# A change to a kernel

A Trainium2 kernel in Tile for eight cores. Each change is traced through the code before it is run; then its result is given, and at the end why.

## The inputs

From the reference program:

~~~python
kernel_name = 'mk_flamingo_gated_d1_seqx_r4_f0c29f'
~~~

The reference program's inputs, by name, type and shape, before any split over the cores:

~~~text
x: bfloat16 [64, 128, 512]
ctx_2048: bfloat16 [64, 128, 512]
g_xattn: bfloat16 [1]
g_ffn: bfloat16 [1]
L0_xattn_Wh: bfloat16 [4, 128, 128]
L0_xattn_wg_w: bfloat16 [512, 512]
L0_xattn_wo_w: bfloat16 [512, 512]
L0_xattn_gn_gamma: bfloat16 [512]
L0_xattn_gn_beta: bfloat16 [512]
L0_ffn_gate_w: bfloat16 [1408, 512]
L0_ffn_up_w: bfloat16 [1408, 512]
L0_ffn_down_w: bfloat16 [512, 1408]
L0_ffn_gate_s: bfloat16 [1408]
L0_ffn_up_s: bfloat16 [1408]
L0_ffn_down_s: bfloat16 [512]
~~~

## The kernel

This version passes the check below.

~~~python
import contextlib
import numpy as np
import ml_dtypes
from concourse import mybir
BF = mybir.dt.bfloat16
F32 = mybir.dt.float32
ALU = mybir.AluOpType
ACT = mybir.ActivationFunctionType
G8 = [list(range(8))]
NB = 8
H = 4
NJ = 11
FS = 704
def input_shard_spec():
    r = ("core_a", "core_b", "hbm")
    return {
        "x": (r, None, None),
        "ctx_2048": (r, None, None),
        "L0_ffn_gate_w": (r, None),
        "L0_ffn_up_w": (r, None),
        "L0_ffn_down_w": (r, None),
        "L0_ffn_gate_s": (r,),
        "L0_ffn_up_s": (r,),
        "L0_ffn_down_s": (r,),
    }
def _decay_T():
    gam = 1.0 - 2.0 ** (-5.0 - np.arange(H, dtype=np.float64))
    idx = np.arange(128, dtype=np.float64)
    expo = idx[None, :] - idx[:, None]
    d = np.where(expo[None] <= 0, gam[:, None, None] ** np.minimum(expo[None], 0.0), 0.0)
    dn = d / np.sqrt(d.sum(axis=-1))[:, None, :]
    dn = dn / np.sqrt(128.0)
    return np.ascontiguousarray(dn.transpose(2, 0, 1).reshape(128, H * 128)).astype(np.float32)
LAT = 0.3
class Buf:
    def __init__(self, pool, make):
        self.pool, self.make, self.t = pool, make, None
        self.users = 0
    def __call__(self):
        if self.t is None:
            self.t = self.make()
        return self.t
class Plan:
    def __init__(self):
        self.ops, self.writers, self.free = [], {}, {}
    def pool(self, name, n):
        self.free[name] = n
    def add(self, eng, dur, fn, r=(), w=(), prio=0.0, bufs=(), lag=0.0):
        deps = set()
        for t in r:
            deps.update(self.writers.get(t, ()))
        i = len(self.ops)
        for t in w:
            self.writers.setdefault(t, []).append(i)
        for b in bufs:
            b.users += 1
        self.ops.append((eng, dur, fn, sorted(deps), prio, list(bufs), lag))
        return i
    def emit(self):
        n = len(self.ops)
        finish, owned, left = {}, set(), {}
        for op in self.ops:
            for b in op[5]:
                left[b] = b.users
        waiting = set(range(n))
        busy, running, order, t = {}, [], [], 0.0
        releases = []
        while waiting or running:
            for e in [e for e in running if e[0] <= t + 1e-9]:
                running.remove(e)
                for b in self.ops[e[1]][5]:
                    left[b] -= 1
                    if left[b] == 0:
                        releases.append((t + LAT, b.pool))
            for x in [x for x in releases if x[0] <= t + 1e-9]:
                releases.remove(x)
                self.free[x[1]] += 1
            nxt = [e[0] for e in running] + [x[0] for x in releases]
            ready = []
            for i in waiting:
                eng, dur, fn, deps, prio, bufs, lag = self.ops[i]
                at, ok = 0.0, True
                for d in deps:
                    if d not in finish:
                        ok = False
                        break
                    f = finish[d] + (0.02 if self.ops[d][0] == eng else LAT)
                    at = max(at, f)
                if not ok:
                    continue
                if at > t + 1e-9:
                    nxt.append(at)
                    continue
                ready.append((prio, i))
            ready.sort()
            for prio, i in ready:
                eng, dur, fn, deps, _, bufs, lag = self.ops[i]
                if busy.get(eng, 0.0) > t + 1e-9:
                    nxt.append(busy[eng])
                    continue
                need = {}
                for b in bufs:
                    if b not in owned:
                        need[b.pool] = need.get(b.pool, 0) + 1
                if any(self.free[p] < c for p, c in need.items()):
                    continue
                for b in bufs:
                    if b not in owned:
                        owned.add(b)
                        self.free[b.pool] -= 1
                busy[eng] = t + dur
                finish[i] = t + dur + lag
                running.append((t + dur + lag, i))
                nxt += [t + dur, t + dur + lag]
                waiting.discard(i)
                order.append(i)
            nxt = [x for x in nxt if x > t + 1e-9]
            if not nxt:
                assert not waiting, "no progress"
                break
            t = min(nxt)
        self.times = (finish, order)
        for i in order:
            self.ops[i][2]()
def kernel(tc, ins, outs):
    nc = tc.nc
    out = outs[0]
    pe, dve, act, pool_e = nc.tensor, nc.vector, nc.scalar, nc.gpsimd
    ET = mybir.EngineType
    pl = Plan()
    add = pl.add
    ident_d = nc.inline_tensor(np.eye(128, dtype=np.float32).astype(ml_dtypes.bfloat16), name="ident_c")
    decay_d = nc.inline_tensor(_decay_T(), name="decay_c")
    with tc.sbuf_pool(name="sb", bufs=1) as P, tc.sbuf_pool(name="wk", bufs=2) as WK, \
            tc.psum_pool(name="psa", bufs=4) as PS, tc.psum_pool(name="psf", bufs=4) as PSF, \
            contextlib.ExitStack() as stack:
        pl.pool("ps", 4)
        pl.pool("pf", 4)
        def ps_buf(dt=F32):
            return Buf("ps", lambda: PS.tile([128, 512 if dt == F32 else 1024], dt, name="ps", tag="ps"))
        def pf_buf(dt=F32):
            return Buf("pf", lambda: PSF.tile([128, 512 if dt == F32 else 1024], dt, name="pf", tag="pf"))
        def wk_buf(shape, dt, tag, bufs):
            pl.free.setdefault(tag, bufs)
            return Buf(tag, lambda: WK.tile(shape, dt, name=tag, tag=tag, bufs=bufs))
        ident = P.tile([128, 128], BF, name="ident")
        X = P.tile([128, NB, 512], BF, name="X")
        C = P.tile([128, NB, 512], BF, name="C", tag="cv")
        wh = P.tile([128, H, 128], BF, name="wh")
        x_in, c_in = ins["x"], ins["ctx_2048"]
        nload = [0]
        def load(dst, src, kb, tok):
            nload[0] += 1
            add("SP", 0.06 + kb / 330.0, lambda: nc.sync.dma_start(out=dst, in_=src), w=[tok], prio=nload[0], lag=2.0)
        load(X[:, 0, :], x_in[0], 131, ("X", 0))
        load(C[:, 0, :], c_in[0], 131, ("C", 0))
        load(ident[:], ident_d[:, :], 33, "ident")
        load(wh[:], ins["L0_xattn_Wh"].rearrange("h d e -> d h e"), 131, "wh")
        for b in range(1, NB):
            load(X[:, b, :], x_in[b], 131, ("X", b))
            load(C[:, b, :], c_in[b], 131, ("C", b))
        decay = P.tile([128, H * 128], F32, name="decay")
        wg = P.tile([128, 4, 512], BF, name="wg")
        wo = P.tile([128, 4, 512], BF, name="wo")
        gw, uw, dw = ins["L0_ffn_gate_w"], ins["L0_ffn_up_w"], ins["L0_ffn_down_w"]
        gn = P.tile([128, 2, 512], BF, name="gn")
        un = P.tile([128, 2, 512], BF, name="un")
        dn = P.tile([64, 1408], BF, name="dn")
        gsc = P.tile([128, 2], BF, name="gsc")
        usc = P.tile([128, 2], BF, name="usc")
        dsc = P.tile([64, 1], BF, name="dsc")
        load(decay[:], decay_d[:, :], 262, "decay")
        for w, (src, t, s, ts) in enumerate(((gw, gn, ins["L0_ffn_gate_s"], gsc), (uw, un, ins["L0_ffn_up_s"], usc))):
            load(t[:, 0, :], src[0:128, :], 131, ("wn", w))
            load(t[:48, 1, :], src[128:176, :], 50, ("wn", w))
            load(ts[:, 0:1], s[0:128].unsqueeze(1), 5, ("wn", w))
            load(ts[:48, 1:2], s[128:176].unsqueeze(1), 5, ("wn", w))
            if w == 0:
                load(wg[:], ins["L0_xattn_wg_w"].rearrange("(k p) e -> p k e", p=128), 524, "wg")
        load(dn[:], dw[:, :], 180, ("wn", 2))
        load(dsc[:], ins["L0_ffn_down_s"][0:64].unsqueeze(1), 5, ("wn", 2))
        gb = P.tile([8, 128], BF, name="gb")
        load(gb[0:4, :], ins["L0_xattn_gn_gamma"].rearrange("(k p) -> k p", p=128), 5, "gb")
        load(gb[4:8, :], ins["L0_xattn_gn_beta"].rearrange("(k p) -> k p", p=128), 5, "gb")
        tg0 = P.tile([128, 2], BF, name="tg0")
        load(tg0[:, 0:1], ins["g_xattn"][:].partition_broadcast(128), 5, "tg0")
        load(tg0[:, 1:2], ins["g_ffn"][:].partition_broadcast(128), 5, "tg0")
        load(wo[:], ins["L0_xattn_wo_w"].rearrange("(k p) e -> p k e", p=128), 524, "wo")
        nhalf = P.tile([128, 8], F32, name="nhalf")
        warm = P.tile([128, 1], F32, name="warm")
        tg = P.tile([128, 2], F32, name="tg")
        add("POOL", 0.1, lambda: pool_e.memset(nhalf[:], -0.5), w=["nhalf"], prio=-100)
        add("ACT", 1.5, lambda: act.activation(warm[:], nhalf[:, 0:1], ACT.Silu), r=["nhalf"], prio=-100)
        recv = P.tile([128, 8, 64], BF, name="recv")
        AT = P.tile([128, H * 128], BF, name="AT")
        walls = [P.tile([128, 8, FS], BF, name="wall%d" % w) for w in range(3)]
        part = P.tile([128, H * 128], BF, name="part")
        stack.enter_context(tc.manual_schedule(engines={ET.PE, ET.DVE, ET.Activation, ET.Pool, ET.SP}))
        ccs = contextlib.ExitStack()
        cc0 = ccs.enter_context(tc.collective(
            replica_groups=G8, shared_outs=[recv[:], AT[:]] + [w[:] for w in walls], sems=5))
        def copy(eng, dst, src):
            return act.copy(dst, src) if eng == "ACT" else dve.tensor_copy(dst, src)
        whT = P.tile([128, H, 128], BF, name="whT")
        G = P.tile([128, H, 128], BF, name="G")
        tpw, gps = ps_buf(BF), ps_buf()
        def f():
            for h in range(H):
                pe.transpose(tpw()[:, h * 128:(h + 1) * 128], wh[:, h, :], ident[:])
        add("PE", 0.5, f, r=["wh", "ident"], w=["tpw"], prio=-50, bufs=[tpw])
        add("ACT", 0.5, lambda: act.copy(whT[:].rearrange("p h d -> p (h d)"), tpw()[:, 0:512]), r=["tpw"], w=["whT"], prio=-50, bufs=[tpw])
        def f():
            for h in range(H):
                pe.matmul(gps()[:, h * 128:(h + 1) * 128], whT[:, h, :], whT[:, h, :], start=True, stop=True)
        add("PE", 0.5, f, r=["whT"], w=["gps"], prio=-50, bufs=[gps])
        add("ACT", 0.5, lambda: act.copy(G[:].rearrange("p h d -> p (h d)"), gps()[:]), r=["gps"], w=["G"], prio=-50, bufs=[gps])
        def ln_ops(key, src, toks, eps, prio, bufs=()):
            mv = P.tile([128, 2], F32, name="mv_%s_%d" % key)
            rr = P.tile([128, 1], F32, name="rr_%s_%d" % key)
            def f():
                st = WK.tile([128, 6], F32, name="st", tag="st", bufs=2)
                vv = WK.tile([128, 1], F32, name="vv", tag="vv", bufs=3)
                dve.bn_stats(st[:], src())
                dve.bn_aggr(mv[:], st[:])
                dve.tensor_scalar(vv[:], mv[:, 1:2], eps, None, op0=ALU.add)
                hold[key] = vv
            add("DVE", 0.85, f, r=toks, w=[("mv",) + key], prio=prio, bufs=bufs)
            add("POOL", 0.6, lambda: pool_e.tensor_tensor(rr[:], hold[key][:], nhalf[:, 0:1], ALU.pow),
                r=[("mv",) + key, "nhalf"], w=[("rr",) + key], prio=prio)
            return mv, rr
        hold = {}
        xnT = P.tile([128, 4, NB, 128], BF, name="xnT")
        kT = P.tile([128, 4, NB, 128], BF, name="kT")
        kgT = P.tile([128, NB, H, 128], BF, name="kgT", tag="xg")
        sc = pf_buf()
        V = None
        sb_V = {}
        def get_V():
            if "V" not in sb_V:
                sb_V["V"] = P.tile([128, NB, 512], BF, name="V", tag="cv")
            return sb_V["V"]
        WT = P.tile([128, 4, NB * 128], BF, name="WT")
        for b in range(NB):
            def cchain(b=b):
                tpc, pkg = ps_buf(BF), ps_buf()
                def f():
                    for k in range(4):
                        pe.transpose(tpc()[:, k * 128:(k + 1) * 128], C[:, b, k * 128:(k + 1) * 128], ident[:])
                add("PE", 0.25, f, r=[("C", b), "ident"], w=[("tpc", b), "Cdone"], prio=b, bufs=[tpc])
                add("ACT", 0.48, lambda: act.copy(kT[:, :, b, :], tpc()[:, 0:512].rearrange("p (k s) -> p k s", k=4)),
                    r=[("tpc", b)], w=[("kT", b)], prio=b, bufs=[tpc])
                def f():
                    for h in range(H):
                        pe.matmul(pkg()[:, h * 128:(h + 1) * 128], G[:, h, :], kT[:, h, b, :], start=True, stop=True)
                add("PE", 0.25, f, r=[("kT", b), "G"], w=[("pkg", b)], prio=b, bufs=[pkg])
                add("ACT", 0.5, lambda: act.copy(kgT[:, b].rearrange("p h s -> p (h s)"), pkg()[:]),
                    r=[("pkg", b)], w=[("kgT", b)], prio=b, bufs=[pkg])
            def xchain(b=b):
                mv, rr = ln_ops(("l1", b), lambda: X[:, b, :], [("X", b)], 1e-5, b)
                xn, tpx = wk_buf([128, 512], BF, "xn", 2), ps_buf(BF)
                add("DVE", 0.33, lambda: dve.tensor_scalar(xn()[:], X[:, b, :], mv[:, 0:1], rr[:], op0=ALU.subtract, op1=ALU.mult),
                    r=[("rr", "l1", b)], w=[("xn", b)], prio=b - 0.5, bufs=[xn])
                def f():
                    for k in range(4):
                        pe.transpose(tpx()[:, k * 128:(k + 1) * 128], xn()[:, k * 128:(k + 1) * 128], ident[:])
                add("PE", 0.25, f, r=[("xn", b), "ident"], w=[("tpx", b)], prio=b - 0.5, bufs=[xn, tpx])
                add("DVE", 0.32, lambda: dve.tensor_copy(xnT[:, :, b, :], tpx()[:, 0:512].rearrange("p (k s) -> p k s", k=4)),
                    r=[("tpx", b)], w=[("xnT", b)], prio=b - 0.5, bufs=[tpx])
                def f():
                    for h in range(H):
                        pe.matmul(sc()[:, h * 128:(h + 1) * 128], kgT[:, b, h, :], xnT[:, h, b, :],
                                  start=(b == 0 and h == 0), stop=(b == NB - 1), skip_group_check=True)
                add("PE", 0.25, f, r=[("kgT", b), ("xnT", b), "sc"], w=["sc"], prio=b - 0.5, bufs=[sc])
            xchain()
            cchain()
        add("DVE", 0.65, lambda: dve.tensor_tensor(part[:], sc()[:], decay[:], ALU.mult), r=["sc", "decay"], w=["part", "kgdone"], prio=-20, bufs=[sc])
        def bcast(dst, src, sem, **kw):
            n = cc0.remote_dma_broadcast_einops(dst, src, remote_sem=cc0.sems[sem], **kw)
            cc0.wait_inc(cc0.sems[sem], n, acquire=[dst])
        add("POOL", 0.3, lambda: bcast(recv[:], part[:], 0, rearrange="R p (S c) -> S p R c", sizes={"c": 64}),
            r=["part"], w=["recv"], prio=-20, lag=1.1)
        pa = ps_buf()
        Ab = P.tile([128, 64], BF, name="Ab")
        Am = P.tile([128, 64], BF, name="Am")
        def f():
            for r in range(8):
                pe.matmul(pa()[:, 0:64], ident[:], recv[:, r, :], start=(r == 0), stop=(r == 7))
        add("PE", 0.3, f, r=["recv"], w=["pa"], prio=-20, bufs=[pa])
        add("ACT", 0.25, lambda: act.activation(Ab[:], pa()[:, 0:64], ACT.Abs), r=["pa"], w=["Ab"], prio=-20, bufs=[pa])
        add("DVE", 0.1, lambda: dve.tensor_scalar(Am[:], Ab[:], 1.0, None, op0=ALU.max), r=["Ab"], w=["Am"], prio=-20)
        add("POOL", 0.3, lambda: bcast(AT[:].rearrange("p (r c) -> p r c", r=8), Am[:], 1, repeat="R p c -> S p R c"),
            r=["Am"], w=["AT", "ATs"], prio=-20, lag=1.1)
        wst = [P.tile([128, FS], BF, name="wst%d" % w) for w in range(3)]
        dps = P.tile([64, 1408], BF, name="dps")
        net = ["ATs"]
        def share(w, prio):
            def f():
                bcast(walls[w][:], wst[w][:], 2 + w, repeat="R p f -> S p R f")
            prev = "ATs" if w == 0 else ("trig", w - 1)
            add("POOL", 0.3, f, r=[("wst", w), prev], w=[("trig", w)], prio=-19 + 0.1 * w)
            add("NET", 4.4, lambda: None, r=[("trig", w)], w=[("wall", w)], prio=w)
        for w, t, ts in ((0, gn, gsc), (1, un, usc)):
            def prep(w=w, t=t, ts=ts):
                sct, tp = wk_buf([128, 2, 512], BF, "wsc", 2), ps_buf(BF)
                def f():
                    dve.tensor_scalar(sct()[:, 0, :], t[:, 0, :], ts[:, 0:1], None, op0=ALU.mult)
                    dve.tensor_scalar(sct()[:48, 1, :], t[:48, 1, :], ts[:48, 1:2], None, op0=ALU.mult)
                add("DVE", 0.65, f, r=[("wn", w)], w=[("wsc", w)], prio=8.2 + w, bufs=[sct])
                def f():
                    tv = tp()[:, 0:FS].rearrange("p (k c) -> p k c", k=4)
                    for k in range(4):
                        pe.transpose(tv[:, k, 0:128], sct()[:, 0, k * 128:(k + 1) * 128], ident[:])
                        pe.transpose(tv[:, k, 128:176], sct()[:48, 1, k * 128:(k + 1) * 128], ident[:48, :48])
                add("PE", 0.5, f, r=[("wsc", w)], w=[("wtp", w)], prio=8.2 + w, bufs=[sct, tp])
                add("ACT", 0.7, lambda: act.copy(wst[w][:], tp()[:, 0:FS]), r=[("wtp", w)], w=[("wst", w)], prio=8.2 + w, bufs=[tp])
            prep()
            share(w, 0)
        def f():
            dnv = dn[:].rearrange("p (r c) -> p r c", r=8)
            dve.tensor_scalar(dps[:, 0:1024].rearrange("p (r c) -> p r c", r=8), dnv[:, :, 0:128], dsc[:, 0:1], None, op0=ALU.mult)
            dve.tensor_scalar(dps[:, 1024:1408].rearrange("p (r c) -> p r c", r=8), dnv[:, :, 128:176], dsc[:, 0:1], None, op0=ALU.mult)
        add("DVE", 1.0, f, r=[("wn", 2)], w=[("wsc", 2)], prio=10.2)
        tpd = ps_buf(BF)
        def f():
            for j in range(NJ):
                pe.transpose(tpd()[:, j * 64:(j + 1) * 64], dps[:, j * 128:(j + 1) * 128], ident[:64, :64])
        add("PE", 0.6, f, r=[("wsc", 2)], w=[("wtp", 2)], prio=10.2, bufs=[tpd])
        add("ACT", 0.7, lambda: act.copy(wst[2][:], tpd()[:, 0:FS]), r=[("wtp", 2)], w=[("wst", 2)], prio=10.2, bufs=[tpd])
        share(2, 0)
        tpg = ps_buf(BF)
        gbT = P.tile([128, 8], F32, name="gbT")
        add("PE", 0.1, lambda: pe.transpose(tpg()[:, 0:8], gb[:], ident[:8, :8]), r=["gb", "ident"], w=["tpg"], prio=11, bufs=[tpg])
        add("DVE", 0.1, lambda: dve.tensor_copy(gbT[:], tpg()[:, 0:8]), r=["tpg"], w=["gbT"], prio=11, bufs=[tpg])
        add("ACT", 0.25, lambda: act.activation(tg[:], tg0[:], ACT.Tanh), r=["tg0"], w=["tg"], prio=11)
        for b in range(NB):
            def vchain(b=b):
                pv = pf_buf()
                e = "ACT" if b % 2 else "DVE"
                def f():
                    for h in range(H):
                        pe.matmul(pv()[:, h * 128:(h + 1) * 128], kT[:, h, b, :], wh[:, h, :], start=True, stop=True)
                add("PE", 0.25, f, r=[("kT", b), "Cdone"], w=[("pv", b)], prio=8.1 + 0.5 * b, bufs=[pv])
                add(e, 0.6, lambda: copy(e, get_V()[:, b, :], pv()[:]), r=[("pv", b)], w=[("V", b)], prio=8.1 + 0.5 * b, bufs=[pv])
            vchain()
        for q in range(2):
            for e in range(4):
                def wchain(q=q, e=e):
                    pw = pf_buf()
                    def f():
                        for k in range(4):
                            pe.matmul(pw()[:], wg[:, k, e * 128:(e + 1) * 128], xnT[:, k, 4 * q:4 * q + 4, :], start=(k == 0), stop=(k == 3))
                    add("PE", 1.0, f, r=["wg"] + [("xnT", 4 * q + i) for i in range(4)], w=[("pw", q, e)], prio=10 + 4 * q, bufs=[pw])
                    add("ACT", 0.5, lambda: act.activation(WT[:, e, q * 512:(q + 1) * 512], pw()[:], ACT.Relu),
                        r=[("pw", q, e)], w=[("WT", q)], prio=10 + 4 * q, bufs=[pw])
                wchain()
        lf = P.tile([128, 2, 4, 8, 48], BF, name="lf")
        for w in range(2):
            def lchain(w=w):
                def f():
                    dve.tensor_copy(lf[:, w], walls[w][:].rearrange("p r (k c) -> p k r c", k=4)[:, :, :, 128:176])
                add("DVE", 0.9, f, r=[("wall", w)], w=[("lf", w)], prio=18)
            lchain()
        def w_block(w, k, j):
            if j < 8:
                return walls[w][:, j, k * 176:k * 176 + 128]
            q = 128 * (j - 8)
            return lf[:, w, k, :, :].rearrange("p r c -> p (r c)")[:, q:q + 128]
        x1 = P.tile([128, NB, 512], F32, name="x1")
        sb_x = {}
        def get_xn2T():
            if 0 not in sb_x:
                sb_x[0] = P.tile([128, 4, NB, 128], BF, name="xn2T", tag="xg")
            return sb_x[0]
        def attn_tail(b):
            pr = 20 + 10 * b - 15
            if b == 0:
                pr = -10
            po, tp, pw, tp2 = ps_buf(), ps_buf(BF), ps_buf(), ps_buf(BF)
            yn, yT, wy = [wk_buf([128, 512], BF, nm, 2) for nm in ("yn", "yT", "wy")]
            xn = wk_buf([128, 512], BF, "xn", 2)
            nm = P.tile([128, 1], F32, name="nm%d" % b)
            def f():
                for h in range(H):
                    pe.matmul(po()[:, h * 128:(h + 1) * 128], AT[:, h * 128:(h + 1) * 128], get_V()[:, b, h * 128:(h + 1) * 128], start=True, stop=True)
            add("PE", 0.27, f, r=["AT", ("V", b), ("wo_done", b - 2)], w=[("po", b)], prio=pr, bufs=[po])
            mv, rr = ln_ops(("o", b), lambda: po()[:], [("po", b)], 1e-3, pr, bufs=[po])
            add("DVE", 0.08, lambda: dve.scalar_tensor_tensor(nm[:], mv[:, 0:1], -1.0, rr[:], op0=ALU.mult, op1=ALU.mult),
                r=[("rr", "o", b)], w=[("nm", b)], prio=pr)
            add("ACT", 0.66, lambda: act.activation(yn()[:], po()[:], ACT.Identity, bias=nm[:], scale=rr[:]),
                r=[("nm", b)], w=[("yn", b)], prio=pr, bufs=[po, yn])
            def f():
                for k in range(4):
                    pe.transpose(tp()[:, k * 128:(k + 1) * 128], yn()[:, k * 128:(k + 1) * 128], ident[:])
            add("PE", 0.27, f, r=[("yn", b)], w=[("ytp", b)], prio=pr, bufs=[yn, tp])
            def f():
                for k in range(4):
                    act.activation(yT()[:, k * 128:(k + 1) * 128], tp()[:, k * 128:(k + 1) * 128], ACT.Identity,
                                   bias=gbT[:, 4 + k:5 + k], scale=gbT[:, k:k + 1])
            add("ACT", 1.1, f, r=[("ytp", b), "gbT"], w=[("yT", b)], prio=pr, bufs=[tp, yT])
            add("DVE", 0.33, lambda: dve.tensor_tensor(wy()[:].rearrange("p (k s) -> p k s", k=4), yT()[:].rearrange("p (k s) -> p k s", k=4),
                                                     WT[:, :, b * 128:(b + 1) * 128], ALU.mult),
                r=[("yT", b), ("WT", b // 4)], w=[("wy", b)], prio=pr, bufs=[yT, wy])
            def f():
                for k in range(4):
                    pe.matmul(pw()[:], wy()[:, k * 128:(k + 1) * 128], wo[:, k, :], start=(k == 0), stop=(k == 3))
            add("PE", 1.06, f, r=[("wy", b), "wo"], w=[("pwo", b), ("wo_done", b)], prio=pr, bufs=[wy, pw])
            add("DVE", 0.67, lambda: dve.scalar_tensor_tensor(x1[:, b, :], pw()[:], tg[:, 0:1], X[:, b, :], op0=ALU.mult, op1=ALU.add),
                r=[("pwo", b), "tg"], w=[("x1", b)], prio=pr, bufs=[pw])
            mv2, rr2 = ln_ops(("l2", b), lambda: x1[:, b, :], [("x1", b)], 1e-5, pr)
            add("DVE", 0.33, lambda: dve.tensor_scalar(xn()[:], x1[:, b, :], mv2[:, 0:1], rr2[:], op0=ALU.subtract, op1=ALU.mult),
                r=[("rr", "l2", b)], w=[("xn2", b)], prio=pr, bufs=[xn])
            def f():
                for k in range(4):
                    pe.transpose(tp2()[:, k * 128:(k + 1) * 128], xn()[:, k * 128:(k + 1) * 128], ident[:])
            add("PE", 0.27, f, r=[("xn2", b)], w=[("xtp", b)], prio=pr, bufs=[xn, tp2])
            add("DVE", 0.32, lambda: dve.tensor_copy(get_xn2T()[:, :, b, :], tp2()[:, 0:512].rearrange("p (k s) -> p k s", k=4)),
                r=[("xtp", b), "kgdone"], w=[("xn2T", b)], prio=pr, bufs=[tp2])
        def ffn(b):
            pr = 20 + 10 * b
            hd = wk_buf([128, 12, 128], BF, "hd", 3)
            for g in range(6):
                def group(g=g):
                    js = [2 * g, 2 * g + 1] if g < 5 else [10]
                    n = len(js) * 128
                    p = pf_buf()
                    sg = wk_buf([128, 256], BF, "sg", 3)
                    def f():
                        for w in range(2):
                            for i, j in enumerate(js):
                                for k in range(4):
                                    pe.matmul(p()[:, w * 256 + i * 128:w * 256 + (i + 1) * 128], w_block(w, k, j), get_xn2T()[:, k, b, :], start=(k == 0), stop=(k == 3))
                    add("PE", 0.53 * len(js), f, r=[("xn2T", b)] + ([("wall", 0), ("wall", 1)] if g < 4 else [("lf", 0), ("lf", 1)]),
                        w=[("pgu", b, g)], prio=pr + 0.1 * g, bufs=[p, hd])
                    add("ACT", 0.36, lambda: act.activation(sg()[:, 0:n], p()[:, 0:n], ACT.Silu), r=[("pgu", b, g)], w=[("sg", b, g)],
                        prio=pr + 0.1 * g, bufs=[p, sg])
                    add("DVE", 0.34, lambda: dve.tensor_tensor(hd()[:, 2 * g:2 * g + len(js), :].rearrange("p j s -> p (j s)"), p()[:, 256:256 + n], sg()[:, 0:n], ALU.mult),
                        r=[("sg", b, g)], w=[("hd", b)], prio=pr + 0.1 * g, bufs=[p, sg, hd])
                group()
            nh = 2 if b == NB - 1 else 1
            nc_ = 512 // nh
            for c in range(nh):
                def down(c=c):
                    p, ob, rx = pf_buf(), wk_buf([128, 512 // nh], BF, "ob%d" % nh, 2), wk_buf([128, 8, 512 // nh], BF, "rx%d" % nh, 3 if nh == 1 else 2)
                    cs = slice(c * nc_, (c + 1) * nc_)
                    def f():
                        for j in range(NJ):
                            pe.matmul(p()[:, 0:nc_], hd()[:, j, :], walls[2][:, c * 8 // nh:(c + 1) * 8 // nh, j * 64:(j + 1) * 64], start=(j == 0), stop=(j == NJ - 1))
                    add("PE", 2.93 / nh, f, r=[("hd", b), ("wall", 2)], w=[("pd", b, c)], prio=pr + 0.7, bufs=[p, hd])
                    add("DVE", 0.67 / nh, lambda: dve.scalar_tensor_tensor(ob()[:], p()[:, 0:nc_], tg[:, 1:2], x1[:, b, cs], op0=ALU.mult, op1=ALU.add),
                        r=[("pd", b, c)], w=[("ob", b, c)], prio=pr - 5, bufs=[p, ob])
                    def f():
                        with tc.collective(replica_groups=G8, shared_outs=[rx()[:]], sems=1) as cc:
                            n = cc.remote_dma_broadcast_einops(rx()[:], ob()[:], remote_sem=cc.sems[0], repeat="R p f -> S p R f")
                            cc.wait_inc(cc.sems[0], n, acquire=[rx()[:]])
                    add("POOL", 1.0, f, r=[("ob", b, c), ("trig", 2), "closed"], w=[("rx", b, c)], prio=pr, bufs=[ob, rx], lag=3.5 / nh)
                    add("SP", 3.3 / nh, lambda: nc.sync.dma_start(out=ov[b][:, :, cs], in_=rx()[:]), r=[("rx", b, c)], w=[], prio=1000 + b, bufs=[rx], lag=2.0)
                down()
        ov = out[:, :, :].rearrange("(r b) p d -> b p r d", b=NB)
        add("POOL", 0.01, lambda: cc_close(), r=[("trig", 2)], w=["closed"], prio=-10)
        def cc_close():
            ccs.close()
        for b in range(NB):
            attn_tail(b)
            ffn(b)
        pl.emit()
~~~

## The check

Each version is built for the chip and then run in the instruction-level simulator with its race detector on. The run must end, and the outputs must be finite and agree with the reference within bounds. A version can fail by a data race, a semaphore race, a deadlock, NaN or inf, wrong values, a read of memory that it has not written, or a refusal by the build. The simulator fills memory that was never written with NaN and refuses most reads of bytes that still belong to an earlier tile. Tile gives a tile its slot at its first write; tiles of one tag take their slots in the order in which the code first writes them, while other ready work may be reordered; a deadlock over slots is found when the kernel is built. The race detector takes semaphore waits and drains, with what follows from them, as order. Queue order serves between TensorE's matmuls and transposes, except in the row-tile case below; on another engine it does not order a compute instruction's write after an earlier compute instruction's read, whatever the distance. It also counts as data races, when nothing orders them, two engines on one PSUM bank and 32-partition quadrant, reads included; two matmuls from different row tiles of one tiling mode into one bank and quadrant; and two Pool instructions in which different Q7 cores both read or both write the same 16 partitions, the cores being counted from each operand's start partition. A wait on an engine's compute instruction covers its earlier compute instructions. Most reads of SBUF or PSUM bytes last written under another tensor's name are refused, padding included.

## Change 1, to the kernel above

~~~diff
--- before.py
+++ after.py
@@ -1,4 +1,5 @@
 import contextlib
+import functools
 import numpy as np
 import ml_dtypes
 from concourse import mybir
@@ -31,7 +32,7 @@
     dn = d / np.sqrt(d.sum(axis=-1))[:, None, :]
     dn = dn / np.sqrt(128.0)
     return np.ascontiguousarray(dn.transpose(2, 0, 1).reshape(128, H * 128)).astype(np.float32)
-LAT = 0.3
+LAT = 0.22
 class Buf:
     def __init__(self, pool, make):
         self.pool, self.make, self.t = pool, make, None
@@ -84,7 +85,7 @@
                     if d not in finish:
                         ok = False
                         break
-                    f = finish[d] + (0.02 if self.ops[d][0] == eng else LAT)
+                    f = finish[d] + ((0.13 if eng == "DVE" else 0.03) if self.ops[d][0] == eng else LAT)
                     at = max(at, f)
                 if not ok:
                     continue
@@ -151,14 +152,23 @@
         nload = [0]
         def load(dst, src, kb, tok):
             nload[0] += 1
-            add("SP", 0.06 + kb / 330.0, lambda: nc.sync.dma_start(out=dst, in_=src), w=[tok], prio=nload[0], lag=2.0)
-        load(X[:, 0, :], x_in[0], 131, ("X", 0))
-        load(C[:, 0, :], c_in[0], 131, ("C", 0))
-        load(ident[:], ident_d[:, :], 33, "ident")
-        load(wh[:], ins["L0_xattn_Wh"].rearrange("h d e -> d h e"), 131, "wh")
-        for b in range(1, NB):
+            add("SP", 0.06 + kb / 330.0, lambda: nc.sync.dma_start(out=dst, in_=src), w=[tok], prio=nload[0], lag=0.9)
+        def load_x(b):
             load(X[:, b, :], x_in[b], 131, ("X", b))
+        def load_c(b):
             load(C[:, b, :], c_in[b], 131, ("C", b))
+        add("SP", 1.1, lambda: None, prio=-1)
+        load_x(0)
+        load_c(0)
+        load(ident[:], ident_d[:, :], 60, "ident")
+        load_x(1)
+        load(wh[:], ins["L0_xattn_Wh"].rearrange("h d e -> d h e"), 240, "wh")
+        load_x(2)
+        load_c(1)
+        for b in range(3, NB):
+            load_x(b)
+            load_c(b - 1)
+        load_c(NB - 1)
         decay = P.tile([128, H * 128], F32, name="decay")
         wg = P.tile([128, 4, 512], BF, name="wg")
         wo = P.tile([128, 4, 512], BF, name="wo")
@@ -166,19 +176,18 @@
         gn = P.tile([128, 2, 512], BF, name="gn")
         un = P.tile([128, 2, 512], BF, name="un")
         dn = P.tile([64, 1408], BF, name="dn")
-        gsc = P.tile([128, 2], BF, name="gsc")
-        usc = P.tile([128, 2], BF, name="usc")
-        dsc = P.tile([64, 1], BF, name="dsc")
+        gsc = P.tile([128, 176], BF, name="gsc")
+        usc = P.tile([128, 176], BF, name="usc")
+        dsc = P.tile([128, 64], BF, name="dsc")
         load(decay[:], decay_d[:, :], 262, "decay")
         for w, (src, t, s, ts) in enumerate(((gw, gn, ins["L0_ffn_gate_s"], gsc), (uw, un, ins["L0_ffn_up_s"], usc))):
             load(t[:, 0, :], src[0:128, :], 131, ("wn", w))
             load(t[:48, 1, :], src[128:176, :], 50, ("wn", w))
-            load(ts[:, 0:1], s[0:128].unsqueeze(1), 5, ("wn", w))
-            load(ts[:48, 1:2], s[128:176].unsqueeze(1), 5, ("wn", w))
+            load(ts[:], s[:].partition_broadcast(128), 60, ("wn", w))
             if w == 0:
                 load(wg[:], ins["L0_xattn_wg_w"].rearrange("(k p) e -> p k e", p=128), 524, "wg")
         load(dn[:], dw[:, :], 180, ("wn", 2))
-        load(dsc[:], ins["L0_ffn_down_s"][0:64].unsqueeze(1), 5, ("wn", 2))
+        load(dsc[:], ins["L0_ffn_down_s"][:].partition_broadcast(128), 30, ("wn", 2))
         gb = P.tile([8, 128], BF, name="gb")
         load(gb[0:4, :], ins["L0_xattn_gn_gamma"].rearrange("(k p) -> k p", p=128), 5, "gb")
         load(gb[4:8, :], ins["L0_xattn_gn_beta"].rearrange("(k p) -> k p", p=128), 5, "gb")
@@ -217,18 +226,16 @@
         def ln_ops(key, src, toks, eps, prio, bufs=()):
             mv = P.tile([128, 2], F32, name="mv_%s_%d" % key)
             rr = P.tile([128, 1], F32, name="rr_%s_%d" % key)
-            def f():
-                st = WK.tile([128, 6], F32, name="st", tag="st", bufs=2)
-                vv = WK.tile([128, 1], F32, name="vv", tag="vv", bufs=3)
-                dve.bn_stats(st[:], src())
-                dve.bn_aggr(mv[:], st[:])
-                dve.tensor_scalar(vv[:], mv[:, 1:2], eps, None, op0=ALU.add)
-                hold[key] = vv
-            add("DVE", 0.85, f, r=toks, w=[("mv",) + key], prio=prio, bufs=bufs)
-            add("POOL", 0.6, lambda: pool_e.tensor_tensor(rr[:], hold[key][:], nhalf[:, 0:1], ALU.pow),
-                r=[("mv",) + key, "nhalf"], w=[("rr",) + key], prio=prio)
+            st = P.tile([128, 6], F32, name="st_%s_%d" % key)
+            add("DVE", 0.6, lambda: dve.bn_stats(st[:], src()), r=toks, w=[("st",) + key], prio=prio, bufs=bufs)
+            add("DVE", 0.075, lambda: dve.bn_aggr(mv[:], st[:]), r=[("st",) + key], w=[("mv",) + key], prio=prio)
+            vv = P.tile([128, 1], F32, name="vv_%s_%d" % key)
+            def f():
+                pool_e.tensor_scalar(vv[:], mv[:, 1:2], eps, None, op0=ALU.add)
+                pool_e.tensor_tensor(rr[:], vv[:], nhalf[:, 0:1], ALU.pow)
+            add("POOL", 0.75, f,
+                r=[("mv",) + key], w=[("rr",) + key], prio=prio)
             return mv, rr
-        hold = {}
         xnT = P.tile([128, 4, NB, 128], BF, name="xnT")
         kT = P.tile([128, 4, NB, 128], BF, name="kT")
         kgT = P.tile([128, NB, H, 128], BF, name="kgT", tag="xg")
@@ -280,52 +287,47 @@
         add("POOL", 0.3, lambda: bcast(recv[:], part[:], 0, rearrange="R p (S c) -> S p R c", sizes={"c": 64}),
             r=["part"], w=["recv"], prio=-20, lag=1.1)
         pa = ps_buf()
-        Ab = P.tile([128, 64], BF, name="Ab")
+        Ab = P.tile([128, 64], F32, name="Ab")
         Am = P.tile([128, 64], BF, name="Am")
         def f():
             for r in range(8):
                 pe.matmul(pa()[:, 0:64], ident[:], recv[:, r, :], start=(r == 0), stop=(r == 7))
         add("PE", 0.3, f, r=["recv"], w=["pa"], prio=-20, bufs=[pa])
-        add("ACT", 0.25, lambda: act.activation(Ab[:], pa()[:, 0:64], ACT.Abs), r=["pa"], w=["Ab"], prio=-20, bufs=[pa])
-        add("DVE", 0.1, lambda: dve.tensor_scalar(Am[:], Ab[:], 1.0, None, op0=ALU.max), r=["Ab"], w=["Am"], prio=-20)
+        def f():
+            dve.tensor_scalar(Ab[:], pa()[:, 0:64], -1.0, 1.0, op0=ALU.mult, op1=ALU.max)
+            dve.tensor_tensor(Am[:], Ab[:], pa()[:, 0:64], ALU.max)
+        add("DVE", 0.35, f, r=["pa"], w=["Am"], prio=-20, bufs=[pa])
         add("POOL", 0.3, lambda: bcast(AT[:].rearrange("p (r c) -> p r c", r=8), Am[:], 1, repeat="R p c -> S p R c"),
             r=["Am"], w=["AT", "ATs"], prio=-20, lag=1.1)
         wst = [P.tile([128, FS], BF, name="wst%d" % w) for w in range(3)]
-        dps = P.tile([64, 1408], BF, name="dps")
-        net = ["ATs"]
         def share(w, prio):
             def f():
                 bcast(walls[w][:], wst[w][:], 2 + w, repeat="R p f -> S p R f")
             prev = "ATs" if w == 0 else ("trig", w - 1)
             add("POOL", 0.3, f, r=[("wst", w), prev], w=[("trig", w)], prio=-19 + 0.1 * w)
-            add("NET", 4.4, lambda: None, r=[("trig", w)], w=[("wall", w)], prio=w)
+            add("NET", 4.0, lambda: None, r=[("trig", w)], w=[("wall", w)], prio=w, lag=0.6)
         for w, t, ts in ((0, gn, gsc), (1, un, usc)):
             def prep(w=w, t=t, ts=ts):
-                sct, tp = wk_buf([128, 2, 512], BF, "wsc", 2), ps_buf(BF)
-                def f():
-                    dve.tensor_scalar(sct()[:, 0, :], t[:, 0, :], ts[:, 0:1], None, op0=ALU.mult)
-                    dve.tensor_scalar(sct()[:48, 1, :], t[:48, 1, :], ts[:48, 1:2], None, op0=ALU.mult)
-                add("DVE", 0.65, f, r=[("wn", w)], w=[("wsc", w)], prio=8.2 + w, bufs=[sct])
+                tp = ps_buf(BF)
                 def f():
                     tv = tp()[:, 0:FS].rearrange("p (k c) -> p k c", k=4)
                     for k in range(4):
-                        pe.transpose(tv[:, k, 0:128], sct()[:, 0, k * 128:(k + 1) * 128], ident[:])
-                        pe.transpose(tv[:, k, 128:176], sct()[:48, 1, k * 128:(k + 1) * 128], ident[:48, :48])
-                add("PE", 0.5, f, r=[("wsc", w)], w=[("wtp", w)], prio=8.2 + w, bufs=[sct, tp])
-                add("ACT", 0.7, lambda: act.copy(wst[w][:], tp()[:, 0:FS]), r=[("wtp", w)], w=[("wst", w)], prio=8.2 + w, bufs=[tp])
+                        pe.transpose(tv[:, k, 0:128], t[:, 0, k * 128:(k + 1) * 128], ident[:])
+                        pe.transpose(tv[:, k, 128:176], t[:48, 1, k * 128:(k + 1) * 128], ident[:48, :48])
+                add("PE", 0.5, f, r=[("wn", w)], w=[("wtp", w)], prio=8.2 + w, bufs=[tp])
+                add("DVE", 0.65, lambda: dve.tensor_tensor(wst[w][:].rearrange("p (c k) -> p k c", k=4), tp()[:, 0:FS].rearrange("p (k c) -> p k c", k=4),
+                                                           ts[:].unsqueeze(1).to_broadcast([128, 4, 176]), ALU.mult),
+                    r=[("wtp", w)], w=[("wst", w)], prio=8.2 + w, bufs=[tp])
             prep()
             share(w, 0)
-        def f():
-            dnv = dn[:].rearrange("p (r c) -> p r c", r=8)
-            dve.tensor_scalar(dps[:, 0:1024].rearrange("p (r c) -> p r c", r=8), dnv[:, :, 0:128], dsc[:, 0:1], None, op0=ALU.mult)
-            dve.tensor_scalar(dps[:, 1024:1408].rearrange("p (r c) -> p r c", r=8), dnv[:, :, 128:176], dsc[:, 0:1], None, op0=ALU.mult)
-        add("DVE", 1.0, f, r=[("wn", 2)], w=[("wsc", 2)], prio=10.2)
         tpd = ps_buf(BF)
         def f():
             for j in range(NJ):
-                pe.transpose(tpd()[:, j * 64:(j + 1) * 64], dps[:, j * 128:(j + 1) * 128], ident[:64, :64])
-        add("PE", 0.6, f, r=[("wsc", 2)], w=[("wtp", 2)], prio=10.2, bufs=[tpd])
-        add("ACT", 0.7, lambda: act.copy(wst[2][:], tpd()[:, 0:FS]), r=[("wtp", 2)], w=[("wst", 2)], prio=10.2, bufs=[tpd])
+                pe.transpose(tpd()[:, j * 64:(j + 1) * 64], dn[:, j * 128:(j + 1) * 128], ident[:64, :64])
+        add("PE", 0.6, f, r=[("wn", 2)], w=[("wtp", 2)], prio=10.2, bufs=[tpd])
+        add("DVE", 0.65, lambda: dve.tensor_tensor(wst[2][:].rearrange("p (j c) -> p j c", j=NJ), tpd()[:, 0:FS].rearrange("p (j c) -> p j c", j=NJ),
+                                                   dsc[:].unsqueeze(1).to_broadcast([128, NJ, 64]), ALU.mult),
+            r=[("wtp", 2)], w=[("wst", 2)], prio=10.2, bufs=[tpd])
         share(2, 0)
         tpg = ps_buf(BF)
         gbT = P.tile([128, 8], F32, name="gbT")
@@ -335,7 +337,7 @@
         for b in range(NB):
             def vchain(b=b):
                 pv = pf_buf()
-                e = "ACT" if b % 2 else "DVE"
+                e = "ACT"
                 def f():
                     for h in range(H):
                         pe.matmul(pv()[:, h * 128:(h + 1) * 128], kT[:, h, b, :], wh[:, h, :], start=True, stop=True)
@@ -346,25 +348,16 @@
             for e in range(4):
                 def wchain(q=q, e=e):
                     pw = pf_buf()
-                    def f():
-                        for k in range(4):
+                    def f(k0):
+                        for k in (k0, k0 + 1):
                             pe.matmul(pw()[:], wg[:, k, e * 128:(e + 1) * 128], xnT[:, k, 4 * q:4 * q + 4, :], start=(k == 0), stop=(k == 3))
-                    add("PE", 1.0, f, r=["wg"] + [("xnT", 4 * q + i) for i in range(4)], w=[("pw", q, e)], prio=10 + 4 * q, bufs=[pw])
+                    for k0 in (0, 2):
+                        add("PE", 0.53, functools.partial(f, k0), r=["wg", ("pw", q, e)] + [("xnT", 4 * q + i) for i in range(4)], w=[("pw", q, e)], prio=10 + 4 * q - 0.1 * k0, bufs=[pw])
                     add("ACT", 0.5, lambda: act.activation(WT[:, e, q * 512:(q + 1) * 512], pw()[:], ACT.Relu),
                         r=[("pw", q, e)], w=[("WT", q)], prio=10 + 4 * q, bufs=[pw])
                 wchain()
-        lf = P.tile([128, 2, 4, 8, 48], BF, name="lf")
-        for w in range(2):
-            def lchain(w=w):
-                def f():
-                    dve.tensor_copy(lf[:, w], walls[w][:].rearrange("p r (k c) -> p k r c", k=4)[:, :, :, 128:176])
-                add("DVE", 0.9, f, r=[("wall", w)], w=[("lf", w)], prio=18)
-            lchain()
         def w_block(w, k, j):
-            if j < 8:
-                return walls[w][:, j, k * 176:k * 176 + 128]
-            q = 128 * (j - 8)
-            return lf[:, w, k, :, :].rearrange("p r c -> p (r c)")[:, q:q + 128]
+            return walls[w][:].rearrange("p r (c k) -> p k (r c)", k=4)[:, k, j * 128:(j + 1) * 128]
         x1 = P.tile([128, NB, 512], F32, name="x1")
         sb_x = {}
         def get_xn2T():
@@ -384,19 +377,30 @@
                     pe.matmul(po()[:, h * 128:(h + 1) * 128], AT[:, h * 128:(h + 1) * 128], get_V()[:, b, h * 128:(h + 1) * 128], start=True, stop=True)
             add("PE", 0.27, f, r=["AT", ("V", b), ("wo_done", b - 2)], w=[("po", b)], prio=pr, bufs=[po])
             mv, rr = ln_ops(("o", b), lambda: po()[:], [("po", b)], 1e-3, pr, bufs=[po])
-            add("DVE", 0.08, lambda: dve.scalar_tensor_tensor(nm[:], mv[:, 0:1], -1.0, rr[:], op0=ALU.mult, op1=ALU.mult),
-                r=[("rr", "o", b)], w=[("nm", b)], prio=pr)
-            add("ACT", 0.66, lambda: act.activation(yn()[:], po()[:], ACT.Identity, bias=nm[:], scale=rr[:]),
-                r=[("nm", b)], w=[("yn", b)], prio=pr, bufs=[po, yn])
+            if b < 2:
+                add("DVE", 0.63, lambda: dve.tensor_scalar(yn()[:], po()[:], mv[:, 0:1], rr[:], op0=ALU.subtract, op1=ALU.mult),
+                    r=[("rr", "o", b)], w=[("yn", b)], prio=pr, bufs=[po, yn])
+            else:
+                add("DVE", 0.08, lambda: dve.scalar_tensor_tensor(nm[:], mv[:, 0:1], -1.0, rr[:], op0=ALU.mult, op1=ALU.mult),
+                    r=[("rr", "o", b)], w=[("nm", b)], prio=pr)
+                add("ACT", 0.66, lambda: act.activation(yn()[:], po()[:], ACT.Identity, bias=nm[:], scale=rr[:]),
+                    r=[("nm", b)], w=[("yn", b)], prio=pr, bufs=[po, yn])
             def f():
                 for k in range(4):
                     pe.transpose(tp()[:, k * 128:(k + 1) * 128], yn()[:, k * 128:(k + 1) * 128], ident[:])
             add("PE", 0.27, f, r=[("yn", b)], w=[("ytp", b)], prio=pr, bufs=[yn, tp])
-            def f():
-                for k in range(4):
+            na = 2 if b < 2 else 4
+            def f():
+                for k in range(na):
                     act.activation(yT()[:, k * 128:(k + 1) * 128], tp()[:, k * 128:(k + 1) * 128], ACT.Identity,
                                    bias=gbT[:, 4 + k:5 + k], scale=gbT[:, k:k + 1])
-            add("ACT", 1.1, f, r=[("ytp", b), "gbT"], w=[("yT", b)], prio=pr, bufs=[tp, yT])
+            add("ACT", 0.345 * na, f, r=[("ytp", b), "gbT"], w=[("yT", b)], prio=pr, bufs=[tp, yT])
+            if na < 4:
+                def f():
+                    for k in range(na, 4):
+                        dve.tensor_scalar(yT()[:, k * 128:(k + 1) * 128], tp()[:, k * 128:(k + 1) * 128], gbT[:, k:k + 1], gbT[:, 4 + k:5 + k],
+                                          op0=ALU.mult, op1=ALU.add)
+                add("DVE", 0.4, f, r=[("ytp", b), "gbT"], w=[("yT", b)], prio=pr, bufs=[tp, yT])
             add("DVE", 0.33, lambda: dve.tensor_tensor(wy()[:].rearrange("p (k s) -> p k s", k=4), yT()[:].rearrange("p (k s) -> p k s", k=4),
                                                      WT[:, :, b * 128:(b + 1) * 128], ALU.mult),
                 r=[("yT", b), ("WT", b // 4)], w=[("wy", b)], prio=pr, bufs=[yT, wy])
@@ -407,7 +411,7 @@
             add("DVE", 0.67, lambda: dve.scalar_tensor_tensor(x1[:, b, :], pw()[:], tg[:, 0:1], X[:, b, :], op0=ALU.mult, op1=ALU.add),
                 r=[("pwo", b), "tg"], w=[("x1", b)], prio=pr, bufs=[pw])
             mv2, rr2 = ln_ops(("l2", b), lambda: x1[:, b, :], [("x1", b)], 1e-5, pr)
-            add("DVE", 0.33, lambda: dve.tensor_scalar(xn()[:], x1[:, b, :], mv2[:, 0:1], rr2[:], op0=ALU.subtract, op1=ALU.mult),
+            add("DVE", 0.46, lambda: dve.tensor_scalar(xn()[:], x1[:, b, :], mv2[:, 0:1], rr2[:], op0=ALU.subtract, op1=ALU.mult),
                 r=[("rr", "l2", b)], w=[("xn2", b)], prio=pr, bufs=[xn])
             def f():
                 for k in range(4):
@@ -429,37 +433,55 @@
                             for i, j in enumerate(js):
                                 for k in range(4):
                                     pe.matmul(p()[:, w * 256 + i * 128:w * 256 + (i + 1) * 128], w_block(w, k, j), get_xn2T()[:, k, b, :], start=(k == 0), stop=(k == 3))
-                    add("PE", 0.53 * len(js), f, r=[("xn2T", b)] + ([("wall", 0), ("wall", 1)] if g < 4 else [("lf", 0), ("lf", 1)]),
+                    add("PE", 0.53 * len(js), f, r=[("xn2T", b)] + [("wall", 0), ("wall", 1)],
                         w=[("pgu", b, g)], prio=pr + 0.1 * g, bufs=[p, hd])
                     add("ACT", 0.36, lambda: act.activation(sg()[:, 0:n], p()[:, 0:n], ACT.Silu), r=[("pgu", b, g)], w=[("sg", b, g)],
                         prio=pr + 0.1 * g, bufs=[p, sg])
                     add("DVE", 0.34, lambda: dve.tensor_tensor(hd()[:, 2 * g:2 * g + len(js), :].rearrange("p j s -> p (j s)"), p()[:, 256:256 + n], sg()[:, 0:n], ALU.mult),
                         r=[("sg", b, g)], w=[("hd", b)], prio=pr + 0.1 * g, bufs=[p, sg, hd])
                 group()
-            nh = 2 if b == NB - 1 else 1
-            nc_ = 512 // nh
-            for c in range(nh):
-                def down(c=c):
-                    p, ob, rx = pf_buf(), wk_buf([128, 512 // nh], BF, "ob%d" % nh, 2), wk_buf([128, 8, 512 // nh], BF, "rx%d" % nh, 3 if nh == 1 else 2)
-                    cs = slice(c * nc_, (c + 1) * nc_)
+            pieces = [(0, 512)] if b < NB - 2 else ([(0, 256), (256, 256)] if b == NB - 2 else [(0, 256), (256, 128), (384, 128)])
+            for c, (c0, cn) in enumerate(pieces):
+                def down(c=c, c0=c0, cn=cn):
+                    p, ob, rx = pf_buf(), wk_buf([128, cn], BF, "ob%d" % cn, 2), wk_buf([128, 8, cn], BF, "rx%d" % cn, 3 if cn == 256 else 2)
+                    cs = slice(c0, c0 + cn)
                     def f():
                         for j in range(NJ):
-                            pe.matmul(p()[:, 0:nc_], hd()[:, j, :], walls[2][:, c * 8 // nh:(c + 1) * 8 // nh, j * 64:(j + 1) * 64], start=(j == 0), stop=(j == NJ - 1))
-                    add("PE", 2.93 / nh, f, r=[("hd", b), ("wall", 2)], w=[("pd", b, c)], prio=pr + 0.7, bufs=[p, hd])
-                    add("DVE", 0.67 / nh, lambda: dve.scalar_tensor_tensor(ob()[:], p()[:, 0:nc_], tg[:, 1:2], x1[:, b, cs], op0=ALU.mult, op1=ALU.add),
+                            pe.matmul(p()[:, 0:cn], hd()[:, j, :], walls[2][:, c0 // 64:(c0 + cn) // 64, j * 64:(j + 1) * 64], start=(j == 0), stop=(j == NJ - 1))
+                    add("PE", 2.93 * cn / 512, f, r=[("hd", b), ("wall", 2)], w=[("pd", b, c)], prio=pr - 2 + 0.1 * c, bufs=[p, hd])
+                    add("DVE", 0.67 * cn / 512 + 0.06, lambda: dve.scalar_tensor_tensor(ob()[:], p()[:, 0:cn], tg[:, 1:2], x1[:, b, cs], op0=ALU.mult, op1=ALU.add),
                         r=[("pd", b, c)], w=[("ob", b, c)], prio=pr - 5, bufs=[p, ob])
-                    def f():
-                        with tc.collective(replica_groups=G8, shared_outs=[rx()[:]], sems=1) as cc:
-                            n = cc.remote_dma_broadcast_einops(rx()[:], ob()[:], remote_sem=cc.sems[0], repeat="R p f -> S p R f")
-                            cc.wait_inc(cc.sems[0], n, acquire=[rx()[:]])
-                    add("POOL", 1.0, f, r=[("ob", b, c), ("trig", 2), "closed"], w=[("rx", b, c)], prio=pr, bufs=[ob, rx], lag=3.5 / nh)
-                    add("SP", 3.3 / nh, lambda: nc.sync.dma_start(out=ov[b][:, :, cs], in_=rx()[:]), r=[("rx", b, c)], w=[], prio=1000 + b, bufs=[rx], lag=2.0)
+                    if b < NB - 2:
+                        def f():
+                            with tc.collective(replica_groups=G8, shared_outs=[rx()[:]], sems=1) as cc:
+                                n = cc.remote_dma_broadcast_einops(rx()[:], ob()[:], remote_sem=cc.sems[0], repeat="R p f -> S p R f")
+                                cc.wait_inc(cc.sems[0], n, acquire=[rx()[:]])
+                        add("POOL", 0.8, f, r=[("ob", b, c), ("trig", 2), "closed"], w=[("rx", b, c), "sent"], prio=pr, bufs=[ob, rx], lag=3.5)
+                    else:
+                        i = len(last)
+                        last.append(rx)
+                        def f():
+                            cc = last_cc()
+                            n = cc.remote_dma_broadcast_einops(rx()[:], ob()[:], remote_sem=cc.sems[i], repeat="R p f -> S p R f")
+                            cc.wait_inc(cc.sems[i], n, acquire=[rx()[:]])
+                        add("POOL", 0.3, f, r=[("ob", b, c), "opened"], w=[("rx", b, c)], prio=pr + i, bufs=[ob, rx], lag=3.5 * cn / 512 + 0.4)
+                    add("SP", 3.3 * cn / 512, lambda: nc.sync.dma_start(out=ov[b][:, :, cs], in_=rx()[:]), r=[("rx", b, c)], w=[], prio=1000 + b, bufs=[rx], lag=2.0)
                 down()
+        last, lcc = [], []
+        def last_cc():
+            return lcc[0]
         ov = out[:, :, :].rearrange("(r b) p d -> b p r d", b=NB)
         add("POOL", 0.01, lambda: cc_close(), r=[("trig", 2)], w=["closed"], prio=-10)
         def cc_close():
             ccs.close()
+        closer = contextlib.ExitStack()
+        def open_last():
+            lcc.append(closer.enter_context(tc.collective(replica_groups=G8, shared_outs=[b()[:] for b in last], sems=len(last))))
         for b in range(NB):
             attn_tail(b)
+            if b == NB - 2:
+                add("POOL", 0.3, open_last, r=["sent"], w=["opened"], prio=1)
             ffn(b)
         pl.emit()
+        for x in lcc:
+            closer.close()
~~~

### Trace

1. Hunks in order.
   - `functools` is imported. `LAT` and the same-engine gap change, which alters only the planned order.
   - The loads are reordered, with an empty SP op added. `gsc`/`usc` become [128,176] and `dsc` [128,64], each loaded by `partition_broadcast`.
   - `ln_ops` is split into two DVE ops and one Pool op, with `st`/`vv` as own `P` tiles.
   - `Ab` becomes F32, and the absolute value moves from ACT to DVE.
   - `sct`, `dps` and `lf` go. The scale is applied after the transpose, and `wst` for w=0,1 is laid out (c k).
   - V copies all go to ACT. The `wchain` matmuls split in two halves.
   - `w_block` reads strided columns of `walls`.
   - For b<2, `yn` moves to DVE and `yT` is shared by ACT and DVE.
   - Output pieces become 512, 256 and 128 wide, with tags `ob%d`/`rx%d`. The last five use one collective opened by `open_last`, with five semaphores.

2. Scales. Are the shapes right? The old code read `s[0:128]` and `s[128:176]`, so a shard holds 176 values, and 64 for down. The transposed tile has weight row c on its free axis: `tv[:, k, c]`. The factor `ts[:].unsqueeze(1).to_broadcast([128, 4, 176])` therefore multiplies row c by s[c] in each k. For down, `tpd` column j*64+c carries row c, and `dsc` is broadcast over j=11. All 128 partitions of the scales are written by the loads. DVE takes one PSUM and one SBUF input and writes SBUF, which is legal. `("wn", w)` covers both weight loads and the scale load, and the wst op follows through `("wtp", w)`. Values match the old ones.

3. Feature order. `wst[w]` element c*4+k is sent, and `walls[w]` is [128,8,704]. The view `"p r (c k) -> p k (r c)"` has strides r=704 and c=4. Since 176*4=704, they merge into one step of 4 elements over 1408. Block j=0 covers features 0..127, j=1 covers 128..255 (crossing r=0 into r=1 at 176), and j=10 ends at 1407. Down used to permute through `dps` to match `lf`. It now takes `dn[:, j * 128:(j + 1) * 128]`, the natural order, so both sides agree. The Trainium skill puts the stationary column step's range for fast weight load far above 4. A step of 4 stays within the row: 1408*4=5632 elements = 8*704.

4. `ln_ops`. `bn_stats` writes `st`, `bn_aggr` writes `mv`, then Pool writes `vv` and reads it. All start at partition 0, so each Q7 core reads its own partitions, and the framework places the semaphores. The `nhalf` dependency was dropped from the Pool op, yet the memset has priority -100 on the same Pool and is emitted first. Each key has its own `st` and `vv`, so there is no slot reuse. `po` is read by `bn_stats` and later by `yn`, and its `users` count covers both.

5. The clamp. First max(-x,1) in F32, then max of that and x: this gives max(|x|,1). Only one input is PSUM in each instruction. Both run on DVE with `pa` held by the one op.

6. V. `get_V()` takes C's slot (tag `cv`, one buffer). Every pv op lists `"Cdone"`, which has eight writers by then, so the first V write is emitted after the last C transpose. Changing the engine does not move that.

7. `wchain`. For k0=0 the token `("pw", q, e)` has no writer; for k0=2 it has the first half. The ACT op waits on both. Does other PE work between the halves clear the bits? Each `pw` is a full 2 KiB bank from tag `pf`, held by `users`, so another group's start lands in another bank. The second half needs no new buffer, so the plan cannot stall there.

8. `yT` for b<2. ACT reads `tp` columns 0..255 and DVE reads columns 256..511 of the same bf16 bank, on the same quadrants. The two plan ops have no order between them, and neither depends on the other's data. Is this a PSUM collision? The Trainium skill says ACT and DVE reading one bank and quadrant together do collide. The closing point is that both accesses are to one tile, and the framework serializes any same-bank pair of two engines within a tensor, so the emitted order becomes a semaphore. The multiply into `wy` reads `("yT", b)`, whose writers are both ops. `nm0`/`nm1` are simply never used.

9. Pieces. b=0..5: (0,512), on `rx512` with 2 slots. b=6: two of 256. b=7: 256, 128, 128. `rx256` has 3 tiles in 3 slots and `rx128` 2 in 2, so the five tiles made by `b()[:]` in `open_last` never need a release. Wall slices are 0:4, 4:6 and 6:8 for b=7; 2*64=128 columns match `p()[:, 0:cn]`. rx bytes: 2*8192+3*4096+2*2048=32768, equal to the old 3*8192+2*4096. `ob` grows by 512 B while `lf` (6144), `dps` (2816) and the `wsc` slots go, so space shrinks.

10. The last collective. `open_last` reads `"sent"`, whose writers when added are the sends of b=0..5, each already closed by its `with`. Its list `last` is complete since `emit` runs after all adds; sems=5 and indices 0..4. Each semaphore takes one broadcast and one wait. `closer.close()` follows `pl.emit()`, inside the pools.

11. `ob256` has 2 slots and three tiles. The third (b=7, c=0) overwrites b=6 c=0's bytes while the collective is still open. Could DVE overwrite a source still being sent? The new tile's first write waits for the old tile's release, which covers all its accessors, the remote DMA included. How that DMA's local completion is tracked lies in unprinted lines. Nothing printed ties it to the collective's close, which would make a cycle.

12. Plan progress. `po` is limited by `("wo_done", b - 2)`; held `ps` and `pf` buffers each have a successor that frees them. Pool order follows a topological order of the data dependencies, so no queue cycle shows.

13. Weighing: no certain fault was found. The riskiest new access is the paired ACT and DVE read of `tp`, closed by same-tensor bank serialization. Next comes the `ob256` reuse in the open collective, closed by the slot release. The forecast is a pass.

Verdict before the run: it passes the check (chance of passing: 77 in 100).

### Result

The version read memory that it had not written, or went out of bounds.

~~~text
concourse.bass_interp.WorkerFailure: Worker process crashed during simulation: 1 (exit code 1), 2 (exit code 1), 3 (exit code 1), 4 (exit code 1), 5 (exit code 1), 6 (exit code 1), 8 (exit code 1)
Worker 1 raised RuntimeError: Attempt to read data for sbuf tensor kgT_139 (id: 34) accessed memory that's uninitialized
(The other workers' errors are in this exception's `raised`, and on stderr.)
~~~

## Trying a fix

Worker 1 reports a read of sbuf tensor kgT_139 (id 34) where nothing was written; the other workers' texts are not shown. `Plan.add` looks up writers at once, yet `xchain()` runs before `cchain()`. So the `sc` matmul's `("kgT", b)` finds no writer, and only planned times order it after the copy. Recounted for b=0, the old plan put the copy near 7.69 and `sc` near 7.79. With the empty SP op, X(1) before `wh` at kb 240, `lag=0.9` and the split `ln_ops`, `sc` comes near 6.56, before `pkg` near 7.61 and the `kgT` copy near 8.49. A repair must record the missing dependency. Adding `cchain()` first does so for every b; restoring times would leave the hole. No other printed token read this way lacks a needed writer.

~~~diff
--- before.py
+++ after.py
@@ -279,6 +279,6 @@
                                   start=(b == 0 and h == 0), stop=(b == NB - 1), skip_group_check=True)
                 add("PE", 0.25, f, r=[("kgT", b), ("xnT", b), "sc"], w=["sc"], prio=b - 0.5, bufs=[sc])
+            cchain()
             xchain()
-            cchain()
         add("DVE", 0.65, lambda: dve.tensor_tensor(part[:], sc()[:], decay[:], ALU.mult), r=["sc", "decay"], w=["part", "kgdone"], prio=-20, bufs=[sc])
         def bcast(dst, src, sem, **kw):
~~~

With `cchain()` added first, every `sc` matmul depends on its own `kgT` copy, and `part` with `kgdone` follows all eight, so `xn2T` takes the slot later. No buffer or byte is added; the waiting matmul holds only `sc`, so the plan should not stall. The C chain needs nothing from the X chain. What remains is what the early stop hid: the third `ob256` tile inside the open collective, and the five-semaphore collective itself. Chance of passing: 84 in 100.

The patched version passed the check.

The run confirms that registering the `kgT` writer first removes the failure; the modelled times were not measured, and the patched version was not run on a chip. The patch cures the fault: the `sc` matmul now waits for the copy whose data it reads. It gives up no part of the change and no legitimate overlap, and no other place needs mending. The `ob256` reuse and the five-semaphore collective that the forecast left open also passed in this run.

## Why change 1 failed

`add` builds dependencies from writers registered so far: `deps.update(self.writers.get(t, ()))`. A token with no writer yet gives no edge, silently, and `emit` then orders the two ops only by its modelled times, priorities and free buffers. The rule comes from the code. Before the change only the older timings protected these lines. A chip's result would be wrong too: the emitted program reads a block of `kgT` before that block is written.

The trace in hindsight. No step visited the score matmul or the `xchain()` / `cchain()` order, since those lines are unchanged. Step 1 said `LAT` and the gap alter "only the planned order", and step 12 asked for "a topological order of the data dependencies" of the Pool queue alone, where it holds. The missing edge lies between ACT and PE, and no step checked that every read token had a registered writer. Step 13's "no certain fault was found" and its forecast of a pass were therefore wrong. Step 10 stated the very rule, "whose writers when added are the sends of b=0..5", and step 6 used it too, but only for `"sent"` and `"Cdone"`; step 7 also saw a read token with no writer.

Running `add` by hand for b=0 would have shown it. With planned order as the only protection, the new load order and durations had to be timed. Step 11's doubt about `ob256` did not produce this failure; the patched version leaves those lines alone and passed.

To carry over. When a change retimes a hand-written planner that resolves tokens at `add` time, check for every read token whose data the op needs that its writer was added earlier in program order, in unchanged code too (a first use such as `("pw", q, e)` for `k0` = 0 needs none); a missing edge may have been hidden only by the old timings.
